# A change to a kernel

A Trainium2 kernel in raw Bass. Each change is traced through the code before it is run; then its result is given, and at the end why.

## The inputs

From the reference program:

~~~python
kernel_name = 'mk_xattn_ffn_d2_seqx_r4_fc6c06'
~~~

The reference program's inputs, by name, type and shape:

~~~text
x: float32 [128, 128, 256]
ctx_1024: float32 [128, 128, 256]
mask_1x1xSxS2_ik1: int32 [1, 1, 128, 128]
L0_xattn_w_q: float32 [256, 256]
L0_xattn_b_q: float32 [256]
L0_xattn_w_k: float32 [256, 256]
L0_xattn_b_k: float32 [256]
L0_xattn_w_v: float32 [256, 256]
L0_xattn_b_v: float32 [256]
L0_xattn_w_o: float32 [256, 256]
L0_xattn_b_o: float32 [256]
L0_ffn_Wg: float32 [256, 8]
L0_ffn_bg: float32 [8]
L0_ffn_W1: float32 [8, 256, 1024]
L0_ffn_b1: float32 [8, 1024]
L0_ffn_W2: float32 [8, 1024, 256]
L0_ffn_b2: float32 [8, 256]
L1_xattn_Wv: float32 [16, 16]
L1_xattn_Wk: float32 [16, 16]
L1_xattn_Wq: float32 [16, 16]
L1_xattn_Wo: float32 [256, 256]
L1_xattn_bo: float32 [256]
L1_ffn_W_fc: float32 [1024, 256]
L1_ffn_W_proj: float32 [256, 1024]
~~~

## The kernel

This version passes the check below. Parts that the changes do not touch are left out, as marked.

~~~python
from contextlib import ExitStack
import numpy as np
import concourse.bass as bass
from concourse import mybir
F32 = mybir.dt.float32
F16 = mybir.dt.float16
BF16 = mybir.dt.bfloat16
I32 = mybir.dt.int32
U32 = mybir.dt.uint32
ALU = mybir.AluOpType
ACT = mybir.ActivationFunctionType
AX = mybir.AxisListType
P = 128
S = 128
D = 256
KB = D // P
HEADS = 16
DK = D // HEADS
PAIR = 2
QB = HEADS // 2
EXP = 8
HID = 1024
HB = HID // P
EPS = 1e-5
LN_X, CTX_X, W_X, QK_X, Y_X, H_X = 10, 6, 8, 6, 6, 6
PARTS = 3
# ... lines 27 to 30 left out
def p2(e):
    return float(2.0 ** e)
class Unit:
    def __init__(self, base, off):
        self.base, self.off = base, off
        self.slot, self.slot4 = off % 2, off % 4
        self.static = isinstance(base, int)
        self.no = base * LOOP + off
        self.turn = base * (LOOP // 2) + off // 2
    def back(self, lag):
        return Unit(self.base, self.off - lag)
    def of(self, buffers):
        return buffers[self.no % len(buffers)]
class Sig:
    def __init__(self, sem, per=1):
        self.sem, self.per = sem, per
    def wait(self, eng, unit, k=None):
        k = self.per if k is None else k
        v = unit.no * self.per + k
        if unit.static and v <= 0:
            return
        eng.wait_ge(self.sem, v)
# ... lines 53 to 55 left out
    def inc(self, dma, unit):
        dma.then_inc(self.sems[unit.slot], 16)
    def wait(self, eng, unit):
        if unit.static and unit.no < 0:
            return
        eng.wait_ge(self.sems[unit.slot], (unit.turn + 1) * (16 * self.n))
def settle(eng, ticks):
    eng.sem_inc(ticks, 1)
def run_steps(eng, tasks, count, depth):
    for s in range(count + depth):
        for lag, task in tasks:
            if 0 <= s - lag < count:
                task(Unit(0, s - lag))
# ... lines 69 to 71 left out
        self.at = {u[0]: i for i, u in enumerate(users)}
    def wait(self, eng, name, unit):
        n = self.at[name]
        step = unit.off + self.users[n][1]
        for m in range(n - 1, n - 1 - 8 * len(self.users), -1):
            _, lag, freed, k = self.users[m % len(self.users)]
            before = Unit(unit.base, step + m // len(self.users) - lag)
            if unit.static and not 0 <= before.off < self.count:
                continue
            freed.wait(eng, before, k)
            return
class Kit:
    def __init__(self, nc, ctx, stage, whole=None):
        self.nc, self.ctx, self.stage, self.whole, self.sems = nc, ctx, stage, whole or self, []
    def sb(self, name, shape, dt):
        return self.ctx.enter_context(self.nc.sbuf_tensor(f"{self.stage}_{name}", shape, dt))
    def ps(self, name, banks=1):
        return self.ctx.enter_context(self.nc.psum_tensor(f"{self.stage}_{name}", [P, 512 * banks], F32))
    def sem(self, name):
        self.whole.sems.append(self.nc.alloc_semaphore(name=f"{self.stage}_{name}"))
        return self.whole.sems[-1]
# ... lines 93 to 95 left out
    def sig(self, name, per=1):
        return Sig(self.sem(name), per)
    def dsig(self, name, n=1):
        return DmaSig([self.sem(f"{name}_a"), self.sem(f"{name}_b")], n)
# ... lines 100 to 103 left out
def together(nc, *programs):
    with nc.Block() as block:
        for name in ("sync", "tensor", "scalar", "vector", "gpsimd"):
            def run(eng, parts=[p[name] for p in programs if name in p]):
                for part in parts:
                    part(eng)
            {"sync": block.sync, "tensor": block.tensor, "scalar": block.scalar, "vector": block.vector,
             "gpsimd": block.gpsimd}[name](run)
# ... lines 112 to 115 left out
    c["ones6"] = k.sb("ones6", [P, D], F16)
# ... lines 117 to 131 left out
def weight_buffers(k, mats, rows):
    out = {}
    for name, w, tr in mats:
        n_out, n_in = w.shape if tr else w.shape[::-1]
        out[name] = tuple(k.sb(f"{name}_{x}", [P, n_in // P, n_out], F16) for x in ("hi", "lo"))
    for name, b in rows:
        out[name] = k.sb(f"{name}_rows", [P, b.shape[0] * b.shape[1]], F16)
    return out
# ... lines 140 to 144 left out
        hi, lo = out[name]
        raw = kk.sb(f"{name}_raw", [P, r // P, n], F32)
# ... lines 147 to 158 left out
        raw, parts = kk.sb(f"{name}_rawrow", [r, n], F32), kk.sb(f"{name}_parts", [r, 2, n], F16)
# ... lines 160 to 162 left out
    s_ld, s_t, s_hi, s_lo, s_row, s_clear = (kk.sem(f"prep_{x}") for x in ("ld", "t", "hi", "lo", "row", "clear"))
    def jobs():
        for n, (blocks, hi, lo) in enumerate(turned):
            yield bank[n % 2][:, 0:len(blocks) * P], hi, lo, n + 1
        for src, hi, lo in plain + biases:
# ... lines 168 to 170 left out
        for to, src in loads:
# ... lines 172 to 189 left out
        for n, (blocks, hi, lo) in enumerate(turned):
# ... lines 191 to 195 left out
    def scalar(act):
        act.wait_ge(s_ld, 16 * len(loads))
        for src, hi, lo, t in jobs():
            if t:
                act.wait_ge(s_t, t)
            act.activation(hi, src, ACT.Copy, scale=p2(W_X)).then_inc(s_hi, 1)
    def vector(v):
        v.wait_ge(s_ld, 16 * len(loads))
        for n, (src, hi, lo, t) in enumerate(jobs()):
# ... lines 205 to 208 left out
def output_bias(kk, w, io, ready):
    column, given = kk.sb("bv_column", [P, KB, 1], F32), kk.sb("bo_rows", [P, D], F32)
    wide = kk.sb("bv_wide", [P, KB, P], F32)
    hi, lo = kk.sb("bv_hi", [P, KB, P], F16), kk.sb("bv_lo", [P, KB, P], F16)
    bank = kk.ps("bv_ps")
    s_ld, s_v, s_pe = (kk.sem(f"bv_{x}") for x in ("ld", "v", "pe"))
# ... lines 215 to 218 left out
    def tensor(pe):
        s_lo, count = ready
# ... lines 221 to 238 left out
class Norm:
# ... lines 240 to 265 left out
    def rstd(self, g, u):
# ... lines 267 to 270 left out
        g.tensor_scalar(self.ve[s][:, :], self.mv[s][:, :, 1], EPS, p2(-2 * LN_X), ALU.add,
                        ALU.mult).then_inc(self.s_ve.sem, 1)
# ... lines 273 to 280 left out
        g.tensor_tensor(self.rs[s][:, :], self.rv[s][:, :], self.valid[:, :], ALU.mult).then_inc(self.s_rs.sem, 1)
    def shift(self, g, u):
        s = u.slot
        g.tensor_scalar(self.nm[s][:, :], self.mv[s][:, :, 0], -1.0, None, ALU.mult).then_inc(self.s_nm.sem, 1)
# ... lines 285 to 287 left out
        g.tensor_tensor(self.nb[s][:, :], self.nm[s][:, :], self.rs[s][:, :], ALU.mult).then_inc(self.s_nb.sem, 1)
    def apply_act(self, act, u, x):
        s = u.slot
        self.s_nb.wait(act, u)
        for a in range(PAIR):
            act.activation(self.xn[s][:, a, :], x[:, a, :], ACT.Identity, bias=self.nb[s][:, a:a + 1],
                           scale=self.rs[s][:, a:a + 1]).then_inc(self.s_xn.sem, 1)
    def split_rows(self, g, u, to, s_high, done):
# ... lines 296 to 298 left out
        g.tensor_copy(to[:, :, 0, :], self.xn[s][:, :, :]).then_inc(s_high.sem, 1)
        s_high.wait(g, u)
        settle(g, self.ticks_g)
        g.tensor_tensor(to[:, :, 1, :], self.xn[s][:, :, :], to[:, :, 0, :], ALU.subtract).then_inc(done.sem, 1)
    def apply(self, g, u, x):
# ... lines 304 to 306 left out
        for a in range(PAIR):
            g.tensor_scalar(self.xn[s][:, a, :], x[:, a, :], self.mv[s][:, a, 0:1],
                            self.rs[s][:, a:a + 1], ALU.subtract, ALU.mult).then_inc(self.s_xn.sem, 1)
# ... lines 310 to 315 left out
def slot_of(buffers, u):
    return buffers[u.slot if len(buffers) == 2 else u.slot4]
def rows_out(sp, dst, rows):
    return sp.dma_start(dst.rearrange("(a s) n -> s a n", a=PAIR), rows.rearrange("p a w d -> p a (w d)"))
def columns_in(sp, to, src):
# ... lines 321 to 327 stand in the diff
    NX = 10
    HB2 = 2 * CH
    exp_scale = p2(-2 * QK_X) * (DK ** -0.5 if first else D ** -0.5)
    x_in, x_out, h_out = (io["x"], io["x1"], io["h"]) if first else (io["x2"], io["x3"], io["h3"])
    with ExitStack() as ctx:
        k = Kit(nc, ctx, f"{k0.stage}_loop", k0.whole)
# ... lines 334 to 352 left out
        x1 = two("x1", [P, PAIR, D], F32)
# ... lines 354 to 358 left out
        qkd = [nc.dram_tensor(f"qk_scratch{int(first)}{i}", (4, D, PAIR * S), F16, kind="Internal").ap() for i in range(2)]
        md = [nc.dram_tensor(f"max_scratch{int(first)}{i}", (PARTS * HEADS, PAIR * S), F16, kind="Internal").ap()
# ... lines 361 to 370 left out
        d_x, d_c, d_xt = k.dsig("d_x"), k.dsig("d_c"), k.dsig("d_xt")
# ... lines 372 to 375 left out
        g = lambda name, per=1: k.sig(name, per)
        s_tx, s_tc, s_xh, s_xl, s_ch, s_cl = g("s_tx"), g("s_tc"), g("s_xh"), g("s_xl"), g("s_ch"), g("s_cl")
        s_q, s_k, s_v, s_qh, s_ql, s_kh, s_kl, s_ve = (g(n) for n in "s_q s_k s_v s_qh s_ql s_kh s_kl s_vev".split())
        s_s, s_mx, s_st, s_e, s_av = (g(n, NP) for n in "s_s s_mx s_st s_e s_av".split())
        s_ye, s_yt, s_rec, s_yn = (g(n, PAIR) for n in "s_ye s_yt s_rec s_yn".split())
        s_m3, s_mt, s_mte = g("s_m3", 6), g("s_mt"), g("s_mte")
# ... lines 382 to 388 stand in the diff
            shared = (("t_1", "t_x", "y0", "t_max"), ("y1", "v", "t_y", "t_c"), ("o", "gate", "q", "k"))
        else:
            plan = [(6, "y1"), (7, "o"), (6, "t_y"), (5, "y0"), (3, "t_max"), (0, "q")]
            shared = ((), ("y1", "o", "y0"), ("t_y", "t_max", "q"))
        read = {"y0": (s_yn, 1), "y1": (s_yn, 2), "t_y": (s_yl, 1), "o": (s_x1, 1), "t_max": (s_mte, 1),
# ... lines 394 to 403 left out
        def half(hh, j):
# ... lines 405 to 408 left out
        with nc.Block() as block:
            @block.sync
            def _(sp):
                def load_x(u):
                    ln0.s_xn.wait(sp, u.back(2))
                    s_x1.wait(sp, u.back(NX))
                    d_x.inc(sp.dma_start(u.of(xin)[:, :, :], xv[u.no]), u)
                def load_xT(u):
                    s_q.wait(sp, u.back(2))
                    d_xt.inc(columns_in(sp, xT[u.slot][:, :, :, :], io["xn"][u.no]), u)
# ... lines 419 to 424 stand in the diff
                def store_x1(u):
                    s_x1.wait(sp, u)
                    d_x1.inc(sp.dma_start(x1v[u.no], x1[u.slot][:, :, :]), u)
                def store_h(u):
                    if not first:
# ... lines 430 to 452 left out
                def stack(u, done, dst, parts):
                    for hh in range(2):
                        for i, part in enumerate(parts):
                            src = part.rearrange("(b h d) n -> h d b n", h=2, d=DK)[hh]
# ... lines 457 to 463 left out
                def stack_k(u):
                    if u.static and u.no < len(kS):
                        sp.wait_ge(s_fill, len(m3) + 2 * (u.no + 1))
# ... lines 467 to 478 left out
                def place_max(u):
                    d_m.wait(sp, u)
                    for hh in range(2):
                        src = md[u.slot].rearrange("(i h b) n -> h i b n", i=PARTS, h=2)[hh]
                        at = 64 * hh + 3 * DK
                        d_mp.inc(sp.dma_start(qS[u.slot4][at:at + PARTS, :, :], src), u)
                if first:
                    tasks = [(0, load_x), (0, load_c), (8, store_x1), (4, store_max), (2, store_k), (2, stack_q),
                             (4, place_max), (2, stack_k), (4, store_ct), (9, store_h), (1, store_q)]
# ... lines 488 to 494 stand in the diff
                    d_h.wait(sp, last)
                    if first:
                        d_ct.wait(sp, last)
                if first:
                    sp.wait_ge(s_idx, 1)
                    sp.dma_start(idx_d, i8[0:n_seq, 0:2]).then_inc(s_idxd, 16)
                    sp.wait_ge(s_idxd, 16)
            @block.gpsimd
            def _(p):
# ... lines 504 to 514 left out
                def maxima(u):
# ... lines 516 to 519 left out
                    part = [m3[s][:, :, 16 * i:16 * i + 16] for i in range(PARTS)]
# ... lines 521 to 546 left out
                def bias_x(u):
# ... lines 548 to 550 left out
                    p.tensor_tensor(x, x, w["bo_b"][:, :].unsqueeze(1).to_broadcast([P, PAIR, D]),
                                    ALU.add).then_inc(s_xb.sem, 1)
# ... lines 553 to 558 left out
                if first:
                    tasks = [(9, rstd1), (2, norm0), (3, bias_x), (4, maxima)]
                else:
                    tasks = [(9, rstd1), (10, rows1), (4, maxima), (4, ctx_as_v)]
                run_steps(p, tasks, units, DEPTH)
            @block.tensor
            def _(pe):
# ... lines 566 to 609 left out
                def kk(u):
# ... lines 611 to 633 left out
                    def go(u):
                        s_mx.wait(pe, u, n)
                        for hh in range(2):
                            pe.matmul(score_bank[:, hh * 512:(hh + 1) * 512], c["identb"][:, :], w["mask"][:, :], start=True,
                                      stop=False, skip_group_check=True)
# ... lines 639 to 661 left out
                    def go(u):
                        s_e.wait(pe, u, n)
                        for hh in range(2):
                            pe.matmul(score_t_bank[:, hh * 512:(hh + 1) * 512], c["identb"][:, :], w["maskT"][:, :],
                                      start=True, stop=False, skip_group_check=True)
# ... lines 667 to 686 left out
                    def go(u):
                        s_ye.wait(pe, u, a + 1)
                        free(f"y{a}", u)
                        for ch in range(CHUNKS):
                            at = slice(ch * P, (ch + 1) * P)
                            m = pe.transpose(ring[f"y{a}"][:, at], yE[u.slot][:, a, at], ident)
                        m.then_inc(s_yt.sem, 1)
# ... lines 694 to 735 left out
            def _(act):
                def hi_part(done, src, dst, after, freed, scale):
                    def go(u):
                        after.wait(act, u)
                        for f, ago in freed:
                            f.wait(act, u.back(ago))
                        act.activation(slot_of(dst, u)[:, 0, :, :], v4(src), ACT.Copy, scale=scale).then_inc(done.sem, 1)
# ... lines 743 to 769 left out
                    def go(u):
                        s_st.wait(act, u, n + 1)
                        s_av.wait(act, u, n - 1)
                        act.activation(pt[n % 2][:, :, :], score_t_bank[:, :].rearrange("p (j n) -> p j n", j=HB2),
                                       ACT.Exp, scale=exp_scale).then_inc(s_e.sem, 1)
                    return go
                def copy_y(a):
                    def go(u):
                        s_av.wait(act, u, 2 * (a + 1))
                        s_yt.wait(act, u.back(2), a + 1)
                        act.activation(yE[u.slot][:, a, :], av_bank[:, :], ACT.Copy).then_inc(s_ye.sem, 1)
# ... lines 781 to 789 left out
                if first:
                    tasks = [(2, hi_k), (4, copy_max), (5, expo(1)), (9, hi_h), (5, copy_y(0)), (5, expo(2)),
                             (2, copy_v), (8, norm1), (1, hi_x), (6, hi_y), (9, copy_gate), (5, expo(3)), (1, hi_q),
                             (5, copy_y(1)), (4, expo(0)), (0, hi_c)]
                else:
                    tasks = [(8, hi_y), (7, expo(3)), (10, norm1), (5, copy_max), (6, expo(0)), (7, copy_y(1)),
# ... lines 796 to 798 left out
            def _(v):
# ... lines 800 to 802 left out
                    def go(u):
                        after.wait(v, u)
                        for f, ago in freed:
                            f.wait(v, u.back(ago))
                        v.scalar_tensor_tensor(out=slot_of(dst, u)[:, w0 + 1, :, :], in0=v4(src), scalar=scale,
                                               in1=slot_of(dst, u)[:, w0, :, :], op0=ALU.mult,
                                               op1=ALU.subtract).then_inc(done.sem, 1)
# ... lines 810 to 819 left out
                def add_x(u):
# ... lines 821 to 827 left out
                    v.scalar_tensor_tensor(out=x1[u.slot][:, :, :],
                                           in0=ring["o"][:, :].rearrange("p (a n) -> p a n", a=PAIR),
                                           scalar=p2(-Y_X - W_X), in1=u.of(xin)[:, :, :], op0=ALU.mult,
                                           op1=ALU.add).then_inc(s_x1.sem, 1)
# ... lines 832 to 834 left out
                def row_max(n):
                    a, g4 = n // 2, n % 2
                    def go(u):
                        s_s.wait(v, u, n + 1)
                        if n == 0:
                            s_m3.wait(v, u.back(2))
                        to = mx[u.slot][:, a, :].rearrange("p (h g j) -> p h g j", h=2, g=2)[:, :, g4, :]
                        v.tensor_reduce(to, score_bank[:, :].rearrange("p (h j n) -> p h j n", h=2, j=CH), AX.X,
                                        ALU.max).then_inc(s_mx.sem, 1)
                    return go
                def norm_y(a):
                    def go(u):
                        s_yt.wait(v, u, a + 1)
                        s_y2.wait(v, u.back(2))
                        y = ring[f"y{a}"][:, :].rearrange("p (h n) -> p h n", n=2 * DK)
                        v.reciprocal(rec[u.slot][:, a, :], y[:, :, DK]).then_inc(s_rec.sem, 1)
                        s_rec.wait(v, u, a + 1)
                        r = rec[u.slot][:, a, :].rearrange("p (hh b) -> p hh b", hh=2).unsqueeze(3)
                        v.tensor_tensor(yn[u.slot][:, a, :].rearrange("p (b hh d) -> p hh b d", hh=2, d=DK),
                                        y[:, :, 0:DK].rearrange("p (hh b) d -> p hh b d", hh=2),
                                        r.to_broadcast([P, 2, QB, DK]), ALU.mult).then_inc(s_yn.sem, 1)
                    return go
                def top(u):
# ... lines 858 to 863 left out
                    if u.static and u.no == 0:
                        v.max_index(i8[:, :], g8[0][:, 0, :], gl[0][:, 0, :]).then_inc(s_idx, 1)
                    v.tensor_copy(glog_top[:, bass.ts(u.no, PAIR), :], g8[u.slot][:, :, 0:2]).then_inc(s_gt.sem, 1)
                if first:
                    tasks = [(4, row_max(2)), (8, add_x), (2, lo_x), (7, lo_y), (4, row_max(3)), (1, norm0_stats),
                             (2, lo_q), (6, norm_y(0)), (8, norm1_stats), (10, top), (1, lo_c), (2, lo_k),
                             (3, row_max(0)), (6, norm_y(1)), (3, row_max(1)), (9, lo_h)]
                else:
                    tasks = [(6, norm_y(0)), (3, row_max(1)), (8, norm1_stats), (6, norm_y(1)), (3, row_max(2)),
                             (1, lo_q), (7, add_x), (3, row_max(3)), (6, lo_y), (2, row_max(0))]
                run_steps(v, tasks, units, DEPTH)
def gates(kk, top, gate, n_seq):
    e, d = kk.sb("gate_e", [P, n_seq], F32), kk.sb("gate_d", [P, n_seq], F32)
    s = kk.sem("s_gate")
    def vector(v):
        v.tensor_tensor(d[:, :], top[:, :, 1], top[:, :, 0], ALU.subtract).then_inc(s, 1)
        v.wait_ge(s, 2)
        v.tensor_scalar(d[:, :], e[:, :], 1.0, None, ALU.add).then_inc(s, 1)
        v.wait_ge(s, 3)
        v.reciprocal(d[:, :], d[:, :]).then_inc(s, 1)
        v.wait_ge(s, 4)
        v.tensor_scalar(gate[:, :, 0], d[:, :], p2(-H_X - W_X), None, ALU.mult).then_inc(s, 1)
        v.wait_ge(s, 5)
        v.tensor_tensor(gate[:, :, 1], gate[:, :, 0], e[:, :], ALU.mult)
    def scalar(act):
# ... lines 889 to 933 stand in the diff
        idx, units = w["idx"], listed.shape[1]
# ... lines 935 to 945 stand in the diff
                                                         skip_runtime_bounds_check_because="VectorE has clamped them")
    return values
def experts(nc, k0, c, w, late, io, n_seq, gate):
    units = n_seq // PAIR
    NC = PAIR * 2 * 2
    with ExitStack() as ctx:
        k = Kit(nc, ctx, f"{k0.stage}_loop", k0.whole)
        two = lambda name, shape, dt: [k.sb(f"{name}{i}", shape, dt) for i in range(2)]
# ... lines 954 to 960 stand in the diff
        hh = [k.sb(f"hh{i}", [P, 4, S], F16) for i in range(NH)]
        hl = [k.sb(f"hl{i}", [P, 4, S], F16) for i in range(NH)]
        hid_bank = [k.ps(f"hid{i}") for i in range(4)]
        y_bank = [[k.ps(f"moe_y{a}{ex}") for ex in range(2)] for a in range(PAIR)]
        d_h, d_x, d_o, d_xr = k.dsig("m_h"), k.dsig("m_x"), k.dsig("m_o"), k.dsig("m_xr")
# ... lines 966 to 972 stand in the diff
            @block.sync
            def _(sp):
# ... lines 975 to 992 stand in the diff
                    ln.rstd(g, u)
                    ln.shift(g, u)
                def rows(u):
                    d_xr.wait(g, u.back(2))
                    ln.split_rows(g, u, xr[u.slot], s_xrh, s_xr)
                def bias(u):
# ... lines 999 to 1005 stand in the diff
                def read(u):
                    values = read_experts(nc, pe, w["idx"], u.no, slice(0, 6))
                    e_before.update({2: values[0], 3: values[1]})
                    e_now.update(enumerate(values[2:]))
                def read_last(u):
                    if u.static and u.no == units - 1:
                        values = read_experts(nc, pe, w["idx"], units, slice(0, 2))
                        e_before.update({2: values[0], 3: values[1]})
                def up(n):
                    a, ex, half = n // 4, n // 2 % 2, n % 2
                    def go(u):
# ... lines 1017 to 1020 left out
                        for j in range(4):
                            cols = slice((4 * half + j) * P, (4 * half + j + 1) * P)
# ... lines 1023 to 1030 left out
                def down(n, table):
                    a, ex, half = n // 4, n // 2 % 2, n % 2
                    def go(u):
                        s_lo.wait(pe, u, n + 1)
                        if n % 4 == 0:
                            s_x2.wait(pe, u.back(1), a + 1)
                        e = table[2 * a + ex]
                        o = y_bank[a][ex]
                        for j in range(4):
# ... lines 1040 to 1050 stand in the diff
                for n in range(NC):
                    tasks.append((1, up(n)))
                    tasks.append((1, down(n - 3, e_now)) if n >= 3 else (2, down(n + NC - 3, e_before)))
                run_steps(pe, tasks, units, 3)
            @block.scalar
            def _(act):
                e_now = {}
                def read(u):
                    e_now.update(enumerate(read_experts(nc, act, w["idx"], u.no, slice(2, 6))))
                def gelu(n):
                    a, ex, half = n // 4, n // 2 % 2, n % 2
                    def go(u):
                        s_m1.wait(act, u, n + 1)
                        s_lo.wait(act, u, n + 1 - NF)
                        e = e_now[2 * a + ex]
                        for j in range(4):
                            i = act.activation(hf[n % NF][:, j, :], hid_bank[n % 4][:, j * S:(j + 1) * S], ACT.Gelu,
                                               bias=w["b1"][:, bass.ds(e * HB + (4 * half + j), 1)],
                                               scale=p2(-LN_X - W_X))
                        i.then_inc(s_ge.sem, 1)
# ... lines 1071 to 1077 left out
            def _(v):
                def split(n):
                    def go(u):
                        s_ge.wait(v, u, n + 1)
                        s_m2.wait(v, u, n + 1 - NH)
                        v.tensor_scalar(hh[n % NH][:, :, :], hf[n % NF][:, :, :], p2(H_X), None, ALU.mult)\
                         .then_inc(s_hi.sem, 1)
                        s_hi.wait(v, u, n + 1)
                        v.scalar_tensor_tensor(out=hl[n % NH][:, :, :], in0=hf[n % NF][:, :, :], scalar=p2(H_X),
# ... lines 1087 to 1121 stand in the diff
            "wo": (k.sb("wo2_hi", [P, KB, D], F16), k.sb("wo2_lo", [P, KB, D], F16)),
            "mask": k.sb("mask4", [P, CH * S], BF16), "maskT": k.sb("maskT4", [P, CH * S], BF16),
            "valid": k.sb("valid", [P, PAIR], F32), "bo_b": k.sb("bo_b", [P, D], F32)}
def prepare_shared_heads(kk, c, w, io):
    masked = -1e20 * p2(2 * QK_X)
    bd = [kk.sb(f"bd{i}", [P, P], F32) for i in range(3)]
# ... lines 1128 to 1131 left out
    b1, b2, b3, b4 = (kk.ps(f"sh_ps{i}") for i in range(4))
    s_z, s_ld, s_mk, s_pe, s_v, s_a, s_row = (kk.sem(f"sh_{x}") for x in ("z", "ld", "mk", "pe", "v", "a", "row"))
    def gpsimd(g):
# ... lines 1135 to 1137 left out
        g.dma_start(w["bo_b"][:, :], io["L1_xattn_bo"].to_broadcast([P, D])).then_inc(s_ld, 16)
        g.dma_start(wo[:, :, :], io["L1_xattn_Wo"].rearrange("(b p) n -> p b n", p=P)).then_inc(s_ld, 16)
        g.wait_ge(s_z, 3)
        for t, name in zip(bd, ("Wq", "Wk", "Wv")):
            for h in range(P // DK):
                at = slice(h * DK, (h + 1) * DK)
                g.dma_start(t[at, at], io[f"L1_xattn_{name}"]).then_inc(s_ld, 16)
    def tensor(pe):
        pe.wait_ge(s_ld, 16 * (3 * (P // DK) + 2))
# ... lines 1147 to 1158 left out
    def scalar(act):
        act.wait_ge(s_pe, 1)
        act.activation(w["wa"][0][:, 0, :], b1[:, 0:P], ACT.Copy, scale=p2(W_X)).then_inc(s_a, 1)
        act.wait_ge(s_pe, 3)
        act.activation(w["wo"][0][:, :, :], v4(b3[:, :]), ACT.Copy, scale=p2(W_X)).then_inc(s_a, 1)
    def vector(v):
        v.wait_ge(s_pe, 2)
        v.tensor_copy(woT[:, :, :], v4(b2[:, :])).then_inc(s_v, 1)
# ... lines 1167 to 1172 left out
        v.tensor_scalar(away[:, :], w["valid"][:, :], masked, None, ALU.mult).then_inc(s_row, 1)
        v.wait_ge(s_row, 2 + PAIR)
        for j in range(CH):
            v.tensor_scalar(w["mask"][:, j * S:(j + 1) * S], mi[:, :], 0.0, away[:, 0:1], ALU.is_equal,
                            ALU.mult).then_inc(s_v, 1)
# ... lines 1178 to 1187 left out
F_X = 4
# ... lines 1189 to 1192 left out
    for _ in range(STEPS):
# ... lines 1194 to 1200 left out
        lo, hi = 0, int(np.array(4.0 * FIRE, np.float32).view(np.uint32))
# ... lines 1202 to 1209 left out
def spiking(nc, k0, c, w, io, n_seq):
    units = n_seq // PAIR
    NC = HB // 2
    at_least = spike_steps()
    with ExitStack() as ctx:
# ... lines 1215 to 1227 left out
        d_h, d_x, d_o = k.dsig("p_h"), k.dsig("p_x"), k.dsig("p_o")
        s_m1, s_r, s_q, s_hi, s_m2 = (k.sig(f"p_{n}", NC) for n in "m1 r q hi m2".split())
        V_LOW = NC // 2
# ... lines 1231 to 1245 left out
        with nc.Block() as block:
            @block.sync
            def _(sp):
# ... lines 1249 to 1254 left out
                def store(u):
# ... lines 1256 to 1261 left out
            def _(pe):
                def up(n):
                    def go(u):
# ... lines 1265 to 1268 left out
                        for j in range(2):
                            cols = slice((2 * n + j) * P, (2 * n + j + 1) * P)
# ... lines 1271 to 1292 left out
                tasks = []
# ... lines 1294 to 1298 left out
            def _(act):
                def relu(n):
                    def go(u):
                        s_m1.wait(act, u, n + 1)
                        s_q.wait(act, u.back(1), n + 1)
                        act.activation(r[n][:, :, :], v4(hid_bank[n][:, :]), ACT.Relu,
                                       scale=p2(F_X // 2 - LN_X - W_X)).then_inc(s_r.sem, 1)
                    return go
                def square(n):
                    def go(u):
                        s_r.wait(act, u, n + 1)
                        s_m2.wait(act, u.back(1), n + 1)
                        act.activation(fh[n][:, :, :], r[n][:, :, :], ACT.Square).then_inc(s_hi.sem, 1)
                    return go
                def copy_y(u):
                    s_m2.wait(act, u)
                    s_out.wait(act, u.back(2))
                    act.activation(y[u.slot][:, :, :], y_bank[u.slot][:, :].rearrange("p (a n) -> p a n", a=PAIR), ACT.Copy,
                                   scale=p2(-F_X - W_X)).then_inc(s_y.sem, 1)
                tasks = []
# ... lines 1319 to 1324 left out
            def _(g):
                def sq(n):
                    def go(u):
                        s_r.wait(g, u, n + 1)
                        wait_low(g, u.back(1), n)
                        g.tensor_tensor(q[n][:, :, :], r[n][:, :, :], r[n][:, :, :], ALU.mult).then_inc(s_q.sem, 1)
                    return go
                def low(n):
                    return lambda u: low_part(g, u, n)
                tasks = []
# ... lines 1335 to 1338 left out
            def _(v):
                def count(n):
                    def go(u):
# ... lines 1342 to 1348 left out
                        v.scalar_tensor_tensor(out=cnt[n % 2][:, :, :], in0=yy, scalar=at_least[n],
                                               in1=cnt[(n - 1) % 2][:, :, :], op0=ALU.is_ge,
                                               op1=ALU.add).then_inc(s_sp.sem, 1)
                    return go
                def add_spikes(u):
                    d_x.wait(v, u)
                    d_o.wait(v, u.back(2))
                    s_sp.wait(v, u)
                    v.scalar_tensor_tensor(out=out[u.slot][:, :, :], in0=cnt[(STEPS - 1) % 2][:, :, :], scalar=1.0 / STEPS,
                                           in1=x3[u.slot][:, :, :], op0=ALU.mult, op1=ALU.add).then_inc(s_out.sem, 1)
                def low(n):
                    return lambda u: low_part(v, u, n)
                run_steps(v, [(1, low(0)), (1, low(1))] + [(2, count(n)) for n in range(STEPS)] + [(2, add_spikes)], units, 3)
def build(nc, io, n_seq=128):
    with ExitStack() as ctx:
        k = Kit(nc, ctx, "all")
        for name in ("x1", "x2", "x3"):
            io[name] = nc.dram_tensor(f"{name}_scratch", (n_seq, S, D), F32, kind="Internal").ap()
# ... lines 1367 to 1380 stand in the diff
            mats = [("wq", io["L0_xattn_w_q"], True), ("wk", io["L0_xattn_w_k"], True), ("wv", io["L0_xattn_w_v"], True),
                    ("wo", io["L0_xattn_w_o"], True), ("wg", io["L0_ffn_Wg"], False)]
            biases = [("bq", io["L0_xattn_b_q"]), ("bk", io["L0_xattn_b_k"]), ("bg", io["L0_ffn_bg"])]
            w = weight_buffers(k1, mats, biases)
            w["bo_b"] = k1.sb("bo_b", [P, D], F32)
            with ExitStack() as tmp:
                kk = Kit(nc, tmp, "prep1", k1)
# ... lines 1388 to 1404 stand in the diff
            k3 = Kit(nc, c3, "phase3")
            attention(nc, k3, c, w_late, io, n_seq, False)
            k3.end_phase()
        with ExitStack() as c4:
            k4 = Kit(nc, c4, "phase4")
            spiking(nc, k4, c, w_late, io, n_seq)
_ROWS = ("L0_xattn_b_q", "L0_xattn_b_k", "L0_xattn_b_v", "L0_xattn_b_o", "L0_ffn_bg", "L1_xattn_bo")
def kernel(**inputs):
# ... lines 1413 to 1416 left out
    arrays, io = {}, {}
    short = {"ctx_1024": "ctx", "mask_1x1xSxS2_ik1": "mask"}
    for name, value in inputs.items():
# ... lines 1420 to 1424 left out
        io[key] = nc.dram_tensor(f"in_{key}", a.shape, mybir.dt.from_np(a.dtype), kind="ExternalInput").ap()
    n_seq = io["x"].shape[0]
    io["out"] = nc.dram_tensor("out_x", tuple(io["x"].shape), F32, kind="ExternalOutput").ap()
# ... lines 1428 to 1430 left out
~~~

## The check

Each version is built for the chip and then run in the instruction-level simulator with its race detector on. The run must end, and the outputs must be finite and agree with the reference within bounds. A version can fail by a data race, a semaphore race, a deadlock, NaN or inf, wrong values, a read of memory that it has not written, or a refusal by the build. The simulator fills memory that was never written with NaN and refuses most reads of bytes that still belong to an earlier tile.

## Change 1, to the kernel above

~~~diff
--- before.py
+++ after.py
@@ -321,7 +321,7 @@
     return sp.dma_start(to.rearrange("p w b n -> p (w b) n"), src, transpose=True)
 def v4(t):
     return t.rearrange("p (b n) -> p b n", b=KB)
-def attention(nc, k0, c, w, io, n_seq, first, glog_top=None, idx_d=None):
+def attention(nc, k0, c, w, io, n_seq, first, glog_top=None, idx_d=None, raw_ahead=()):
     units = n_seq // PAIR
     NP = 4
     DEPTH = 10
@@ -382,7 +382,7 @@
         s_y2, s_yh, s_yl, s_o, s_x1, s_t1, s_hh, s_hl = (g(n) for n in "s_y2 s_yh s_yl s_o s_x1 s_t1 s_hh s_hl".split())
         s_g, s_gl, s_g8, s_gt = g("s_g"), g("s_gl"), g("s_g8", PAIR), g("s_gt")
         s_xb, s_hrh, s_hr = g("s_xb"), g("s_hrh"), g("s_hr")
-        s_idx, s_idxd = k.sem("s_idx"), k.sem("s_idxd")
+        s_idx, s_idxd, s_late = k.sem("s_idx"), k.sem("s_idxd"), k.sem("s_late")
         if first:
             plan = [(10, "t_1"), (7, "y1"), (3, "v"), (8, "o"), (2, "t_x"), (7, "t_y"), (10, "gate"), (2, "q"),
                     (1, "t_c"), (6, "y0"), (2, "k"), (4, "t_max")]
@@ -419,6 +419,17 @@
                 def load_r(u):
                     s_x1.wait(sp, u.back(2))
                     d_x.inc(sp.dma_start(u.of(xin)[:, :, :], xv[u.no]), u)
+                def ahead(u):
+                    n, at = divmod(u.no - units // 2, 4)
+                    if n not in range(4) or at:
+                        return
+                    if first:
+                        raw, sem = raw_ahead[n]
+                        src = expert_sources(io)[n]
+                        sp.dma_start(raw_view(raw, src), src).then_inc(sem, 16)
+                    else:
+                        to, src = (w["wf"], io["wfr"]) if n < 2 else (w["wp"], io["wpr"])
+                        sp.dma_start(to[n % 2], src[n % 2], transpose=True).then_inc(s_late, 16)
                 def load_c(u):
                     (s_tc if first else s_ve).wait(sp, u.back(2))
                     d_c.inc(sp.dma_start(cin[u.slot][:, :, :], cv[u.no]), u)
@@ -488,7 +499,9 @@
                 else:
                     tasks = [(3, store_q), (3, stack_k), (5, store_max), (7, load_r), (3, stack_q), (4, load_c),
                              (5, place_max), (0, load_xT), (8, store_x1), (10, store_h)]
-                run_steps(sp, tasks, units, DEPTH)
+                run_steps(sp, tasks + [(0, ahead)], units, DEPTH)
+                if not first:
+                    sp.wait_ge(s_late, 64)
                 for s in range(2):
                     last = Unit(0, units - 2 + s)
                     d_x1.wait(sp, last)
@@ -889,45 +902,79 @@
         act.wait_ge(s, 1)
         act.activation(e[:, :], d[:, :], ACT.Exp).then_inc(s, 1)
     return {"vector": vector, "scalar": scalar}
+def late_views(region):
+    part = [region[:, i * HID:(i + 1) * HID].bitcast(F16) for i in range(4)]
+    wf = tuple(t.rearrange("p (b n) -> p b n", b=KB) for t in part[0:2])
+    wp = tuple(t.rearrange("p (b n) -> p b n", b=HB) for t in part[2:4])
+    return {"wf": wf, "wp": wp}
+def late_pieces(io):
+    pieces = []
+    for name, to in (("L1_ffn_W_fc", "wfr"), ("L1_ffn_W_proj", "wpr")):
+        rows, cols = io[name].shape
+        for i in range(rows // P):
+            for j in range(cols // D):
+                at = (slice(i * P, (i + 1) * P), slice(j * D, (j + 1) * D))
+                pieces.append((io[name][at], io[to][0][at], io[to][1][at]))
+    return pieces
+def expert_sources(io):
+    out = []
+    for e in range(EXP):
+        for i in range(2):
+            at = slice(i * KB // 2, (i + 1) * KB // 2)
+            out.append(io["L0_ffn_W1"][e].rearrange("(b p) n -> p b n", p=P)[:, at, :])
+            at = slice(i * HB // 2, (i + 1) * HB // 2)
+            out.append(io["L0_ffn_W2"][e].rearrange("(b p) n -> p b n", p=P)[:, at, :])
+    return out
+def raw_view(raw, src):
+    return raw.rearrange("p (b n) -> p b n", b=src.shape[1])
 def expert_buffers(k, n_seq):
     return {"w1_hi": k.sb("w1_hi", [P, EXP, KB, HID], F16), "w1_lo": k.sb("w1_lo", [P, EXP, KB, HID], F16),
             "w2": k.sb("w2", [P, EXP, HB, 2, D], F16),
             "b1": k.sb("b1T", [P, EXP * HB], F32),
             "idx": k.sb("idx", [1, n_seq // PAIR + 1, 8], U32)}
-def prepare_experts(kk, c, w, io, idx_d):
-    SLOTS, HALVES = 4, 2
+def prepare_experts(kk, c, w, io, idx_d, first_raw, s_first):
+    LAST = 6
+    sources = expert_sources(io)
     jobs = []
     for e in range(EXP):
-        for i in range(HALVES):
-            at = slice(i * KB // HALVES, (i + 1) * KB // HALVES)
-            jobs.append((io["L0_ffn_W1"][e].rearrange("(b p) n -> p b n", p=P)[:, at, :],
-                         w["w1_hi"][:, e, at, :], w["w1_lo"][:, e, at, :]))
-            at = slice(i * HB // HALVES, (i + 1) * HB // HALVES)
-            jobs.append((io["L0_ffn_W2"][e].rearrange("(b p) n -> p b n", p=P)[:, at, :],
-                         w["w2"][:, e, at, 0, :], w["w2"][:, e, at, 1, :]))
-    raw = [kk.sb(f"expert_raw{i}", [P, KB * HID // HALVES], F32) for i in range(SLOTS)]
+        for i in range(2):
+            at = slice(i * KB // 2, (i + 1) * KB // 2)
+            jobs.append((w["w1_hi"][:, e, at, :], w["w1_lo"][:, e, at, :]))
+            at = slice(i * HB // 2, (i + 1) * HB // 2)
+            jobs.append((w["w2"][:, e, at, 0, :], w["w2"][:, e, at, 1, :]))
+    more = [kk.sb(f"expert_raw{i}", [P, HID], F32) for i in range(4)]
+    raw = first_raw + [t[:, :] for t in more]
+    slots = len(raw)
     b1r = kk.sb("b1_raw", [EXP * HB, P], F32)
     listed = kk.sb("experts_listed", [1, idx_d.shape[0] // PAIR, 2 * PAIR], U32)
     bank = kk.ps("b1_ps")
-    s_ld = [kk.sem(f"expert_ld{i}") for i in range(SLOTS)]
+    s_ld = s_first + [kk.sem(f"expert_ld{i}") for i in range(len(more))]
     s_hi, s_lo, s_b, s_t, s_i = (kk.sem(f"expert_{x}") for x in ("hi", "lo", "b", "t", "i"))
     def view(i):
-        return raw[i % SLOTS][:, :].rearrange("p (b n) -> p b n", b=jobs[i][1].shape[1])
+        return raw_view(raw[i % slots], sources[i])
     def sync(sp):
+        for i in range(len(first_raw), slots):
+            sp.dma_start(view(i), sources[i]).then_inc(s_ld[i], 16)
         sp.dma_start(b1r[:, :], io["L0_ffn_b1"].rearrange("e (b p) -> (e b) p", p=P)).then_inc(s_b, 16)
         sp.dma_start(listed[:, :, :], idx_d.rearrange("(o u a) n -> o u (a n)", o=1, a=PAIR)).then_inc(s_i, 16)
-        for i, (src, hi, lo) in enumerate(jobs):
-            if i >= SLOTS:
-                sp.wait_ge(s_lo, i - SLOTS + 1)
-            sp.dma_start(view(i), src).then_inc(s_ld[i % SLOTS], 16)
+        for i in range(slots, len(jobs)):
+            sp.wait_ge(s_lo, i - slots + 1)
+            sp.dma_start(view(i), sources[i]).then_inc(s_ld[i % slots], 16)
     def tensor(pe):
         pe.wait_ge(s_b, 16)
         pe.transpose(bank[:, 0:EXP * HB], b1r[:, :], c["ident"][0:EXP * HB, 0:EXP * HB]).then_inc(s_t, 1)
-    def scalar(act):
-        for i, (src, hi, lo) in enumerate(jobs):
-            act.wait_ge(s_ld[i % SLOTS], 16 * (i // SLOTS + 1))
-            act.activation(hi, view(i), ACT.Copy, scale=p2(W_X)).then_inc(s_hi, 1)
+    def high(act, some):
+        for i in some:
+            act.wait_ge(s_ld[i % slots], 16 * (i // slots + 1))
+            act.activation(jobs[i][0], view(i), ACT.Copy, scale=p2(W_X)).then_inc(s_hi, 1)
+    def low(v, some):
+        for i in some:
+            hi, lo = jobs[i]
+            v.wait_ge(s_hi, i + 1)
+            v.scalar_tensor_tensor(out=lo, in0=view(i), scalar=p2(W_X), in1=hi, op0=ALU.mult,
+                                   op1=ALU.subtract).then_inc(s_lo, 1)
     def vector(v):
+        low(v, range(len(jobs) - LAST))
         v.wait_ge(s_t, 1)
         v.tensor_copy(w["b1"][:, :], bank[:, 0:EXP * HB])
         v.wait_ge(s_i, 16)
@@ -935,11 +982,9 @@
         v.memset(idx[:, 0:1, 0:2], 0)
         v.tensor_scalar(idx[:, 0:units, 2:6], listed[:, :, :], EXP - 1, None, ALU.min)
         v.tensor_scalar(idx[:, 1:units + 1, 0:2], listed[:, :, 2:4], EXP - 1, None, ALU.min)
-        for i, (src, hi, lo) in enumerate(jobs):
-            v.wait_ge(s_hi, i + 1)
-            v.scalar_tensor_tensor(out=lo, in0=view(i), scalar=p2(W_X), in1=hi, op0=ALU.mult,
-                                   op1=ALU.subtract).then_inc(s_lo, 1)
-    return {"sync": sync, "tensor": tensor, "scalar": scalar, "vector": vector}
+    rest = range(len(jobs) - LAST, len(jobs))
+    return ({"sync": sync, "tensor": tensor, "scalar": lambda act: high(act, range(len(jobs) - LAST)), "vector": vector},
+            {"scalar": lambda act: high(act, rest), "vector": lambda v: low(v, rest)})
 def read_experts(nc, eng, idx, row, cols):
     at = idx[0:1, bass.ds(row, 1), cols].rearrange("p o n -> p (o n)")
     _, values = nc.values_load_multi_w_load_instructions(at, engines=[eng.engine], min_val=0, max_val=EXP - 1,
@@ -954,7 +999,6 @@
         hT = two("moe_h", [P, 2, KB, PAIR * S], F16)
         x1 = two("moe_x1", [P, PAIR, D], F32)
         x2 = two("moe_x2", [P, PAIR, D], F32)
-        sums = [k.sb(f"moe_t{i}", [P, PAIR, D], F32) for i in range(2)]
         xr = two("moe_xr", [P, PAIR, 2, D], F16)
         NH, NF = 4, 2
         hf = [k.sb(f"hf{i}", [P, 4, S], F32) for i in range(NF)]
@@ -966,7 +1010,13 @@
         ln = Norm(k, "ln0b", c, k.sem("ticks_v"), k.sem("ticks_g"), late["valid"], products=1)
         s_xrh, s_xr, s_xb = k.sig("m_xrh"), k.sig("m_xr"), k.sig("m_xb")
         s_m1, s_ge, s_hi, s_lo, s_m2 = (k.sig(f"m_{n}", NC) for n in "m1 ge hi lo m2".split())
-        s_t, s_x2 = k.sig("m_t", 3 * PAIR), k.sig("m_x2", PAIR)
+        s_t, s_x2 = k.sig("m_t", 5 * PAIR), k.sig("m_x2", PAIR)
+        s_b2, s_b2x = k.sem("m_b2"), k.sem("m_b2x")
+        pieces = late_pieces(io)
+        lw = k.sb("late_raw", [P, D], F32)
+        lh, ll = k.sb("late_hi", [P, D], F16), k.sb("late_lo", [P, D], F16)
+        d_lw, d_ls = k.dsig("m_lw"), k.dsig("m_ls", 2)
+        s_lx, s_lh, s_ll = k.sig("m_lx"), k.sig("m_lh"), k.sig("m_ll")
         x1v = io["x1"].rearrange("(u a) s d -> u s a d", a=PAIR)
         x2v = io["x2"].rearrange("(u a) s d -> u s a d", a=PAIR)
         with nc.Block() as block:
@@ -975,18 +1025,32 @@
                 def load(u):
                     s_m1.wait(sp, u.back(2))
                     d_h.inc(sp.dma_start(hT[u.slot][:, :, :, :], io["h"][u.no]), u)
-                    s_t.wait(sp, u.back(2))
+                    if u.no == 0:
+                        sp.dma_start(w["b2"], io["L0_ffn_b2"].rearrange("(o e) d -> o (e d)", o=1).to_broadcast([P, EXP * D])
+                                     ).then_inc(s_b2, 16)
+                    s_x2.wait(sp, u.back(2))
                     d_x.inc(sp.dma_start(x1[u.slot][:, :, :], x1v[u.no]), u)
+                def load_late(u):
+                    if u.no < len(pieces):
+                        s_ll.wait(sp, u.back(1))
+                        d_lw.inc(sp.dma_start(lw[:, :], pieces[u.no][0]), u)
+                def store_late(u):
+                    if u.no < len(pieces):
+                        s_lh.wait(sp, u)
+                        s_ll.wait(sp, u)
+                        d_ls.inc(sp.dma_start(pieces[u.no][1], lh[:, :]), u)
+                        d_ls.inc(sp.dma_start(pieces[u.no][2], ll[:, :]), u)
                 def store_rows(u):
                     s_xr.wait(sp, u)
                     d_xr.inc(rows_out(sp, io["xn"][u.no], xr[u.slot][:, :, :, :]), u)
                 def store(u):
                     s_xb.wait(sp, u)
                     d_o.inc(sp.dma_start(x2v[u.no], x2[u.slot][:, :, :]), u)
-                run_steps(sp, [(0, load), (3, store_rows), (3, store)], units, 3)
+                run_steps(sp, [(0, load), (1, load_late), (3, store_rows), (3, store), (3, store_late)], units, 3)
                 for s in range(2):
                     d_o.wait(sp, Unit(0, units - 2 + s))
                     d_xr.wait(sp, Unit(0, units - 2 + s))
+                    d_ls.wait(sp, Unit(0, len(pieces) - 2 + s))
             @block.gpsimd
             def _(g):
                 def factors(u):
@@ -999,7 +1063,17 @@
                     x = x2[u.slot][:, :, :]
                     g.tensor_tensor(x, x, late["bo_b"][:, :].unsqueeze(1).to_broadcast([P, PAIR, D]),
                                     ALU.add).then_inc(s_xb.sem, 1)
-                run_steps(g, [(2, factors), (2, rows), (2, bias)], units, 3)
+                def halves(u):
+                    if u.no >= len(pieces):
+                        return
+                    d_lw.wait(g, u)
+                    d_ls.wait(g, u.back(1))
+                    g.tensor_scalar(lw[:, :], lw[:, :], p2(W_X), None, ALU.mult).then_inc(s_lx.sem, 1)
+                    s_lx.wait(g, u)
+                    g.tensor_copy(lh[:, :], lw[:, :]).then_inc(s_lh.sem, 1)
+                    s_lh.wait(g, u)
+                    g.tensor_tensor(ll[:, :], lw[:, :], lh[:, :], ALU.subtract).then_inc(s_ll.sem, 1)
+                run_steps(g, [(2, factors), (2, rows), (2, bias), (2, halves)], units, 3)
             @block.tensor
             def _(pe):
                 e_now, e_before = {}, {}
@@ -1040,11 +1114,8 @@
                             row = w["w2"][:, bass.ds(e, 1), 4 * half + j, :, :].rearrange("p o t n -> p (o t n)")
                             pe.matmul(o[:, :], hh[n % NH][:, j, :], row, start=half == 0 and j == 0, stop=False,
                                       skip_group_check=True)
-                            m = pe.matmul(o[:, 0:D], hl[n % NH][:, j, :], row[:, 0:D], start=False, stop=False,
-                                          skip_group_check=True)
-                        if half == 1:
-                            m = pe.matmul(o[:, 0:D], c["ones6"][:, 0:S], w["b2"][:, bass.ds(e * D, D)], start=False,
-                                          stop=True, skip_group_check=True)
+                            m = pe.matmul(o[:, 0:D], hl[n % NH][:, j, :], row[:, 0:D], start=False,
+                                          stop=half == 1 and j == 3, skip_group_check=True)
                         m.then_inc(s_m2.sem, 1)
                     return go
                 tasks = [(1, read), (2, read_last)]
@@ -1087,35 +1158,55 @@
                                                in1=hh[n % NH][:, :, :], op0=ALU.mult, op1=ALU.subtract)\
                          .then_inc(s_lo.sem, 1)
                     return go
+                e_now = {}
+                def read(u):
+                    if u.no == 0:
+                        v.wait_ge(s_b2, 16)
+                        v.tensor_scalar(w["b2"], w["b2"], p2(H_X + W_X), None, ALU.mult).then_inc(s_b2x, 1)
+                        v.wait_ge(s_b2x, 1)
+                    e_now.update(enumerate(read_experts(nc, v, w["idx"], u.no, slice(2, 6))))
+                def weight(u, a, ex):
+                    return gate[:, bass.ds(u.no * PAIR + a, 1), ex]
+                def add_bias(a):
+                    def go(u):
+                        if a == 0:
+                            d_x.wait(v, u)
+                        at = x1[u.slot][:, a, :]
+                        for ex in range(2):
+                            if ex:
+                                s_t.wait(v, u, 5 * a + ex)
+                            v.scalar_tensor_tensor(out=at, in0=w["b2"][:, bass.ds(e_now[2 * a + ex] * D, D)],
+                                                   scalar=weight(u, a, ex), in1=at, op0=ALU.mult,
+                                                   op1=ALU.add).then_inc(s_t.sem, 1)
+                    return go
                 def add(a):
                     def go(u):
                         s_m2.wait(v, u, 4 * (a + 1))
                         if a == 0:
-                            d_x.wait(v, u)
                             d_o.wait(v, u.back(2))
                         at = x1[u.slot][:, a, :]
                         for i in range(4):
                             ex, part = i // 2, i % 2
-                            to, done = (sums[i % 2][:, a, :], s_t) if i < 3 else (x2[u.slot][:, a, :], s_x2)
+                            to, done = (at, s_t) if i < 3 else (x2[u.slot][:, a, :], s_x2)
+                            s_t.wait(v, u, 5 * a + i + 2)
                             v.scalar_tensor_tensor(out=to, in0=y_bank[a][ex][:, part * D:(part + 1) * D],
-                                                   scalar=gate[:, bass.ds(u.no * PAIR + a, 1), ex], in1=at,
+                                                   scalar=weight(u, a, ex), in1=at,
                                                    op0=ALU.mult, op1=ALU.add).then_inc(done.sem, 1)
-                            if i < 3:
-                                s_t.wait(v, u, 3 * a + i + 1)
-                            at = to
                     return go
                 def norm_stats(u):
                     s_x2.wait(v, u)
                     ln.stats(v, u, x2[u.slot])
-                tasks = []
+                tasks = [(1, read)]
                 for n in range(NC):
                     tasks.append((1, split(n)))
+                    if n == 5:
+                        tasks.append((1, add_bias(0)))
                     if n == 3:
                         tasks.append((2, norm_stats))
                     if n == 2:
                         tasks.append((2, add(1)))
                     if n == NC - 1:
-                        tasks.append((1, add(0)))
+                        tasks += [(1, add(0)), (1, add_bias(1))]
                 run_steps(v, tasks, units, 3)
 def shared_head_buffers(k):
     return {"wa": (k.sb("wa_hi", [P, 1, P], F16), k.sb("wa_lo", [P, 1, P], F16)),
@@ -1367,14 +1458,17 @@
         io["h"] = nc.dram_tensor("h_scratch", (n_seq // PAIR, P, 2, KB, PAIR * S), F16, kind="Internal").ap()
         for name in ("xn", "h3"):
             io[name] = nc.dram_tensor(f"{name}_scratch", (n_seq // PAIR, PAIR * S, 2 * D), F16, kind="Internal").ap()
+        io["wfr"] = nc.dram_tensor("wfr_scratch", (2, HID, D), F16, kind="Internal").ap()
+        io["wpr"] = nc.dram_tensor("wpr_scratch", (2, D, HID), F16, kind="Internal").ap()
         io["ct"] = nc.dram_tensor("ct_scratch", (n_seq // PAIR, 2, D, PAIR * S), F16, kind="Internal").ap()
         idx_d = nc.dram_tensor("idx_scratch", (n_seq, 2), U32, kind="Internal").ap()
         top = k.sb("top", [P, n_seq, 2], F32)
         gate = k.sb("gate", [P, n_seq, 2], F32)
         c, make_constants = constants(k)
-        late_mats = [("wf", io["L1_ffn_W_fc"], True), ("wp", io["L1_ffn_W_proj"], True)]
-        late_rows = [("b2", io["L0_ffn_b2"])]
-        w_late = weight_buffers(k, late_mats, late_rows)
+        region = k.sb("region", [P, 4 * HID], F32)
+        first_raw = [region[:, i * HID:(i + 1) * HID] for i in range(4)]
+        s_first = [k.sem(f"first_raw{i}") for i in range(4)]
+        w_late = late_views(region)
         w_late.update(shared_head_buffers(k))
         with ExitStack() as c1:
             k1 = Kit(nc, c1, "phase1")
@@ -1388,17 +1482,16 @@
                 split, clear_rows, place_rows, ready = prepare_weights(kk, c, w, mats, biases)
                 load_bias, fold_bias = output_bias(kk, w, io, ready)
                 together(nc, {"gpsimd": clear_rows}, make_constants, load_bias, split, fold_bias, {"sync": place_rows})
-            attention(nc, k1, c, w, io, n_seq, True, top, idx_d)
+            attention(nc, k1, c, w, io, n_seq, True, top, idx_d, list(zip(first_raw, s_first)))
             k1.end_phase()
         with ExitStack() as c2:
             k2 = Kit(nc, c2, "phase2")
             w = expert_buffers(k2, n_seq)
-            w["b2"] = w_late["b2"]
+            w["b2"] = region[:, 0:EXP * D]
             with ExitStack() as tmp:
                 kk = Kit(nc, tmp, "prep2", k2)
-                split, clear_rows, place_rows, _ = prepare_weights(kk, c, w_late, late_mats, late_rows)
-                together(nc, {"gpsimd": clear_rows}, gates(kk, top, gate, n_seq), split, prepare_shared_heads(kk, c, w_late, io),
-                         prepare_experts(kk, c, w, io, idx_d), {"gpsimd": place_rows})
+                most, rest = prepare_experts(kk, c, w, io, idx_d, first_raw, s_first)
+                together(nc, gates(kk, top, gate, n_seq), most, prepare_shared_heads(kk, c, w_late, io), rest)
             experts(nc, k2, c, w, w_late, io, n_seq, gate)
             k2.end_phase()
         with ExitStack() as c3:
~~~

### Trace

1. The diff hunk by hunk.
 - `attention` gains `raw_ahead=()`.
 - A semaphore `s_late` is added.
 - Sync task `ahead` (lag 0) makes four plain loads into `raw_ahead` slots in the first attention, and four transposing loads into `w["wf"]`/`w["wp"]` in the second.
 - `run_steps(sp, tasks + [(0, ahead)], ...)` is followed by `sp.wait_ge(s_late, 64)` when not first.
 - `late_views`, `late_pieces`, `expert_sources` and `raw_view` are new. `region` is `[P, 4 * HID]` F32.
 - `prepare_experts` goes from 4 to 8 raw slots, four of them in `region`, and its last 6 of 32 jobs are split off.
 - `experts` drops `sums`, makes `s_t` per 10, and adds `s_b2`, `s_b2x`, `lw`, `lh`, `ll`, `d_lw`, `d_ls`, `s_lx`, `s_lh`, `s_ll`.
 - Sync in `experts` loads b2 into `region`, and gains `load_late` (lag 1) and `store_late` (lag 3). GpSimd gains `halves` (lag 2).
 - TensorE loses the b2 matmul. VectorE gains `read` and `add_bias`, and `add` accumulates in place in x1.
 - `build` makes `region`, `s_first` and DRAM scratch `wfr`, `wpr`. Preparation of the late weights is removed.

2. Loads ahead in the first attention. With n_seq = 128, units = 64. `divmod(u.no - 32, 4)` acts at units 32, 36, 40 and 44 for n = 0..3; unit 31 gives n = -1 and returns. Each raw slot has 1024 floats. Source 0 is `[P, 1, 1024]` and source 1 is `[P, 4, 256]`, so both fill a slot. Does anything else write `region` in this phase? The printed lines show no use there. The `s_first` semaphores belong to the "all" Kit, not to `k1`. The body of `end_phase` is left out.

3. Slots in `prepare_experts`. Jobs 0..3 wait for `16 * (i // slots + 1)` = 16 on `s_first`; jobs 4..7 wait for 16 on the new semaphores. Job 8 reloads slot 0 after `s_lo` reaches 1, and job 31 reloads slot 7 after `s_lo` reaches 24. Could the split at 26 starve that load? `low` in the first part reaches 26, so 24 is reached before `rest` starts. `rest` then handles jobs 26..31, whose loads are already issued. The tensor part waits only for `s_b`, which sync issues before any blocking wait. No cycle in the printed lines.

4. b2 in the experts phase. `w["b2"]` is `region[:, 0:2048]`, written by the DMA at unit 0. VectorE waits for `s_b2` 16, scales in place by 2^14, and waits for `s_b2x`. Gate column 0 carries 2^-14 and column 1 is multiplied from it, so the product has the right scale. The read is of filled bytes, and all SBUF operands start at partition 0.

5. The x1 chain. Bias 0 raises `s_t` to 1 and 2. `add(0)` waits for 2, 3, 4, 5 and raises it to 5. Bias 1 reaches 7, with its second instruction waiting for 6. `add(1)` waits for 7, 8, 9, 10. The per-unit count is 10 = `5 * PAIR`. Unit u's `add(1)` runs after `split(2)` of unit u+1, and `add_bias(0)` of u+1 comes after `split(5)`, so ticks stay in unit order. The x1 reload waits for `s_x2` of u-2, whose last increment is the final read. That buffer is guarded.

6. The late pieces. W_fc of 1024 × 256 gives 8 pieces and W_proj of 256 × 1024 gives 8, so 16. The buffers `lw`, `lh`, `ll` are single. The waits are:
 - `load_late(u)`: `s_ll.wait(sp, u.back(1))`.
 - `halves(u)`: `d_lw.wait(g, u)` and `d_ls.wait(g, u.back(1))`, then the increments of `s_lx`, `s_lh`, `s_ll`.
 - `store_late(u)`: waits for `s_lh` and `s_ll` of u, then two DMAs raise `d_ls`.

 Does the sync program issue the store that `halves` needs early enough? The list is `[(0, load), (1, load_late), (3, store_rows), (3, store), (3, store_late)]`, walked in that order in each step.

7. First trips by hand.
 - Step 1: `load(1)`, then `load_late(0)`. Its wait is on unit -1, value 0, so it is skipped, and the load goes out.
 - Step 2: `load(2)` waits for `s_x2` of unit 0, then `load_late(1)` waits for `s_ll` of at least 1. GpSimd step 2 runs `halves(0)`: `d_lw` unit 0 is issued, and `d_ls` unit -1 is skipped. `s_ll` becomes 1 and `load_late(1)` issues. The lag 3 tasks have no unit yet.
 - Step 3: `load(3)` waits for `s_x2` of unit 1, then `load_late(2)` waits for `s_ll` of at least 2. That increment comes from `halves(1)` on GpSimd in step 3. `halves(1)` first does `d_ls.wait(g, Unit 0)`, which is not negative and needs both stores of piece 0.
 - Those stores are in `store_late(0)`, sync step 3, the last entry of the list, behind `load_late(2)`.

8. Could another line break this? A sync wait blocks that engine's later instructions in its own stream, so `store_late(0)` cannot be issued past it. Only `halves` raises `s_ll`, and only `store_late` raises `d_ls`. Unit 2 is below 16, so `load_late(2)` does not return early. The semaphore slot of unit 0 is `d_ls` "a" with turn 0, needing a positive count that no other DMA supplies. The cycle is closed: sync waits for GpSimd's second `s_ll`, and GpSimd waits for sync's first store.

9. Remaining places. The second attention's transposes are all on the sync queue and read `wfr`/`wpr` after the experts phase, which never ends here. Removing the b2 matmul leaves `stop=half == 1 and j == 3` on the last matmul, and `start` is unchanged. Space: `region` is 16 KiB per partition, equal to the four removed 4 KiB weight halves, and the 4 KiB of b2 rows goes away; the removed `sums` cover `lw`, `lh` and `ll`. No refusal follows from that.

10. Weighing. The cycle in steps 7 and 8 depends on no timing: it is in the program order of two engines at step 3 of the expert loop, on every schedule. Nothing earlier in the printed lines fails. The forecast is a hang in the experts phase, with sync stuck at `load_late(2)` and GpSimd at `halves(1)`.

Verdict before the run: it deadlocks (chance of passing: 3 in 100).

### Result

The version deadlocked.

~~~text
DeadlockException: Deadlock detected!
simulate(): machine quiescent with 8 timeline(s) still parked — deadlock:
  Core 0: SP waits for PL, PL waits for SP.
  Core 0: SP is stuck at I-28648 (DMACopy, kernel.py:1036): phase2_loop_m_ll (Sem157) is 1 and must be >= 2. PL I-29293 (TensorTensor, kernel.py:1075) would add 1, but comes 2 instructions after I-29289, where PL is stuck; 14 more instructions would add to it.
  Core 0: PL is stuck at I-29289 (TensorScalarPtr, kernel.py:1071): phase2_loop_m_ls_a (Sem153) is 0 and must be >= 32. SP I-28655 (DMACopy, kernel.py:1041) would add 16, but comes 4 instructions after I-28648, where SP is stuck; 15 more instructions would add to it.
  Core 0: PE is stuck at I-34019 (EventSemaphore, just before kernel.py:1115): phase2_loop_m_lo (Sem145) is 24 and must be >= 25. DVE I-110312 (TensorScalarPtr, kernel.py:1157) would add 1, but comes 12 instructions after I-110276, where DVE is stuck; 487 more instructions would add to it.
  Core 0: DVE is stuck at I-110276 (EventSemaphore, just before kernel.py:1192): phase2_loop_m_o_a (Sem126) is 0 and must be >= 16. SP I-28652 (DMACopy, kernel.py:1048) would add 16, but comes 2 instructions after I-28648, where SP is stuck; 31 more instructions would add to it.
  Core 0: ACT is stuck at I-155261 (FusedRegOps, just before kernel.py:1138): phase2_loop_m_lo (Sem145) is 24 and must be >= 25. DVE I-110312 (TensorScalarPtr, kernel.py:1157) would add 1, but comes 12 instruct
~~~

## Trying a fix

Step 7 found it: SP at `load_late(2)` needs `phase2_loop_m_ll` 2, has 1; PL in `halves(1)` needs `phase2_loop_m_ls_a` 32, has 0. The new sync list must issue `store_late(0)` before `load_late(2)`; moving `load_late` last also frees DVE's `phase2_loop_m_o_a` wait. The printed message is cut.

~~~diff
--- before.py
+++ after.py
@@ -1047,5 +1047,5 @@
                     s_xb.wait(sp, u)
                     d_o.inc(sp.dma_start(x2v[u.no], x2[u.slot][:, :, :]), u)
-                run_steps(sp, [(0, load), (1, load_late), (3, store_rows), (3, store), (3, store_late)], units, 3)
+                run_steps(sp, [(0, load), (3, store_rows), (3, store), (3, store_late), (1, load_late)], units, 3)
                 for s in range(2):
                     d_o.wait(sp, Unit(0, units - 2 + s))
~~~

At sync step s, `store_late(s-3)` needs only GpSimd step s-1, and `load_late(s-1)` then waits for `halves(s-2)`, whose stores are already issued. All buffer waits and counts stay; space is unchanged. The final `d_ls` waits of 256 on each semaphore cover the 16 pieces. The remaining risk is a hidden fault in the second attention's transposes or the late weights, which the failed run never reached. Chance of passing: 87 in 100.

The patched version passed the check.

The run confirms that this reordering lets the check finish, second attention included; the patched version was not run on a chip. It cures the fault and drops no wait. It gives up issuing a piece's load ahead of the trip's stores. In the forecast, "whose stores are already issued" fits only the stores that `halves(s-2)` waits for, those of piece s-3; its own come later. No hunk is proven alone.

## Why change 1 failed

The rule comes from the code and the message: two in-order streams must not each wait for an instruction that stands behind the other's wait. Before the change, apart from the stores' own waits, sync's only waits ahead of a trip's stores were those in `load`, on work two units back, and the stores that this work waits for had gone out in earlier trips. A chip would hang too; the Trainium skill's page on hangs lists unsatisfiable semaphore waits among the causes.

The trace in hindsight. The forecast of a deadlock was right. Steps 7 and 8 decided it, by walking sync's list to its fourth trip and closing the cycle; step 10 named both stops. Step 2 left the body of `end_phase` open as left out. The failing run settles nothing about the second attention's transposes, which it never reached; the patched version keeps them and passed in the simulator.

To carry over. When a pipelined task is added to several engines, write out each engine's order and check that no wait stands ahead of an instruction of its own stream that must run, directly or through other engines, before the wait can be met.
